# A change to a kernel

A Trainium2 kernel in Tile for eight cores. Each change is traced through the code before it is run; then its result is given, and at the end why.

## The inputs

From the reference program:

~~~python
kernel_name = 'mk_flamingo_gated_d1_seqx_r8_05314f'
~~~

The reference program's inputs, by name, type and shape, before any split over the cores:

~~~text
x: bfloat16 [8, 56, 128]
ctx_1024: bfloat16 [8, 1500, 128]
g_xattn: bfloat16 [1]
g_ffn: bfloat16 [1]
L0_xattn_w_q: bfloat16 [128, 1024]
L0_xattn_w_k: bfloat16 [128, 1024]
L0_xattn_w_v: bfloat16 [128, 1024]
L0_xattn_w_o: bfloat16 [1024, 128]
L0_ffn_router_w: bfloat16 [128, 14]
L0_ffn_rms_w: bfloat16 [14, 128]
L0_ffn_w1: bfloat16 [14, 128, 256]
L0_ffn_w2: bfloat16 [14, 256, 128]
L0_ffn_rms_w_s: bfloat16 [2, 128]
L0_ffn_w1_s: bfloat16 [2, 128, 256]
L0_ffn_w2_s: bfloat16 [2, 256, 128]
~~~

## The kernel

This version passes the check below.

~~~python
import concourse.bass as bass
import concourse.tile as tile
from concourse import mybir
F32 = mybir.dt.float32
BF16 = mybir.dt.bfloat16
ACT = mybir.ActivationFunctionType
ALU = mybir.AluOpType
AX = mybir.AxisListType
T = 56
D = 128
E_R = 14
E_S = 2
EPS_LN = 1e-5
EPS_RMS = 1.1920929e-07
EPS_GATE = 1e-9
def input_shard_spec():
    core = ("core_a", "core_b", "hbm")
    return {"x": (core, None, None), "ctx_1024": (core, None, None)}
def kernel(tc, ins, outs):
    nc = tc.nc
    with nc.allow_low_precision(reason="bf16 operands of matmuls"):
        _body(tc, nc, ins, outs[0])
def _body(tc, nc, ins, out):
    with tc.sbuf_pool(name="sb", bufs=1) as sb, tc.psum_pool(name="ps", bufs=1) as ps:
        def st(shape, dt, name):
            return sb.tile(shape, dt, name=name)
        x = st([T, D], BF16, "x")
        ctx = st([T, D], BF16, "ctx")
        wq = st([D, 1024], BF16, "wq")
        wk = st([D, 1024], BF16, "wk")
        wv = st([D, 1024], BF16, "wv")
        wo = st([D, 8, D], BF16, "wo")
        w1 = [st([D, 4, 256], BF16, f"w1_{i}") for i in range(4)]
        w2 = [st([D, 4, 256], BF16, f"w2_{i}") for i in range(4)]
        nc.sync.dma_start(out=ctx[:], in_=ins["ctx_1024"][0, 0:T, :])
        nc.scalar.dma_start(out=x[:], in_=ins["x"][0, :, :])
        nc.sync.dma_start(out=wk[:], in_=ins["L0_xattn_w_k"][:, :])
        nc.scalar.dma_start(out=wq[:], in_=ins["L0_xattn_w_q"][:, :])
        nc.sync.dma_start(out=wv[:], in_=ins["L0_xattn_w_v"][:, :])
        nc.sync.dma_start(out=wo[:], in_=ins["L0_xattn_w_o"][:, :].rearrange("(c p) d -> p c d", p=D))
        W1, W2 = ins["L0_ffn_w1"], ins["L0_ffn_w2"]
        W1S, W2S = ins["L0_ffn_w1_s"], ins["L0_ffn_w2_s"]
        def load_w1(i):
            if i == 0:
                nc.sync.dma_start(out=w1[0][:, 0:2], in_=W1S[:, :, :].rearrange("e d f -> d e f"))
                nc.sync.dma_start(out=w1[0][:, 2:4], in_=W1[0:2, :, :].rearrange("e d f -> d e f"))
            else:
                a = 4 * i - 2
                nc.sync.dma_start(out=w1[i][:], in_=W1[a:a + 4, :, :].rearrange("e d f -> d e f"))
        def load_w2(i):
            if i == 0:
                nc.sync.dma_start(out=w2[0][:, 0:2], in_=W2S[:, :, :].rearrange("e (p c) d -> p e (c d)", c=2))
                nc.sync.dma_start(out=w2[0][:, 2:4], in_=W2[0:2, :, :].rearrange("e (p c) d -> p e (c d)", c=2))
            else:
                a = 4 * i - 2
                nc.sync.dma_start(out=w2[i][:], in_=W2[a:a + 4, :, :].rearrange("e (p c) d -> p e (c d)", c=2))
        for i in range(4):
            load_w1(i)
        for i in range(4):
            load_w2(i)
        rmsw = st([16, D], BF16, "rmsw")
        rw = st([D, E_R], BF16, "rw")
        gb = st([T, 2], BF16, "gb")
        nc.gpsimd.dma_start(out=rmsw[0:2, :], in_=ins["L0_ffn_rms_w_s"][:, :])
        nc.gpsimd.dma_start(out=rmsw[2:16, :], in_=ins["L0_ffn_rms_w"][:, :])
        nc.gpsimd.dma_start(out=rw[:], in_=ins["L0_ffn_router_w"][:, :])
        nc.gpsimd.dma_start(out=gb[:, 0:1], in_=ins["g_xattn"][:].unsqueeze(0).to_broadcast([T, 1]))
        nc.gpsimd.dma_start(out=gb[:, 1:2], in_=ins["g_ffn"][:].unsqueeze(0).to_broadcast([T, 1]))
        ident = st([D, D], BF16, "ident")
        nc.gpsimd.memset(ident[:], 0.0)
        nc.gpsimd.affine_select(out=ident[:], in_=ident[:], compare_op=ALU.not_equal, fill=1.0,
                                base=0, pattern=[[-1, D]], channel_multiplier=1)
        i56 = ident[0:T, 0:T]
        i100 = st([T, T], BF16, "i100")
        nc.vector.tensor_scalar(i100[:], i56, 100.0, None, ALU.mult)
        mask = st([T, 2, 64], BF16, "mask")
        nc.gpsimd.memset(mask[:], 0.0)
        nc.gpsimd.affine_select(out=mask[:], in_=mask[:], compare_op=ALU.is_ge, fill=-100.0,
                                base=0, pattern=[[0, 2], [-1, 64]], channel_multiplier=1)
        bones = st([D, 2], BF16, "bones")
        nc.vector.memset(bones[:], 0.0)
        nc.vector.memset(bones[0:T, 0:1], 1.0)
        nc.vector.memset(bones[64:64 + T, 1:2], 1.0)
        kbd = st([D, 8, 2, 64], BF16, "kbd")
        vbd = st([D, 8, 2, 64], BF16, "vbd")
        nc.gpsimd.memset(kbd[:], 0.0)
        nc.gpsimd.memset(vbd[:], 0.0)
        cst = st([T, 4], F32, "cst")
        e12 = EPS_LN * EPS_RMS / (1.0 + EPS_RMS)
        for j, v in enumerate((EPS_LN, e12, -0.5, 0.5)):
            nc.vector.memset(cst[:, j:j + 1], v)
        eps1, eps12 = cst[:, 0:1], cst[:, 1:2]
        tg = st([T, 2], F32, "tg")
        eg = st([T, 2], F32, "eg")
        nc.scalar.activation(eg[:], gb[:], ACT.Exp, scale=2.0)
        nc.vector.tensor_scalar(eg[:], eg[:], 1.0, None, ALU.add)
        nc.vector.reciprocal(eg[:], eg[:])
        nc.vector.tensor_scalar(tg[:], eg[:], -2.0, 1.0, ALU.mult, ALU.add)
        def transpose(src, n, name, cols=T):
            p = ps.tile([D, cols], BF16, name=name + "_p", tag="m")
            nc.tensor.transpose(p[:], src, ident[0:n, 0:n])
            return p
        ctp = transpose(ctx[:], T, "ct")
        ct = st([D, T], BF16, "ct")
        nc.scalar.copy(ct[:], ctp[:])
        kp = ps.tile([D, 8, T], F32, name="kp", tag="p", bufs=2)
        for p in range(8):
            nc.tensor.matmul(kp[:, p, :], wk[:, p * D:(p + 1) * D], ct[:], start=True, stop=True)
        nc.scalar.copy(kbd[0:64, :, 0, 0:T], kp[0:64])
        nc.vector.tensor_copy(kbd[64:128, :, 1, 0:T], kp[64:128])
        def stats(src, name):
            s6 = st([T, 6], F32, name + "6")
            mv = st([T, 2], F32, name + "mv")
            nc.vector.bn_stats(s6[:], src)
            nc.vector.bn_aggr(mv[:], s6[:])
            return mv
        def rsqrt(var, eps, name):
            l = st([T, 1], F32, name + "l")
            r = st([T, 1], F32, name + "r")
            nc.scalar.activation(l[:], var, ACT.Ln, bias=eps)
            nc.scalar.activation(r[:], l[:], ACT.Exp, scale=-0.5)
            return r
        mv1 = stats(x[:], "s1")
        r1 = rsqrt(mv1[:, 1:2], eps1, "r1")
        xn = st([T, D], BF16, "xn")
        nc.vector.tensor_scalar(xn[:], x[:], mv1[:, 0:1], r1[:], ALU.subtract, ALU.mult)
        xtp = transpose(xn[:], T, "xt")
        xt = st([D, T], BF16, "xt")
        nc.vector.tensor_copy(xt[:], xtp[:])
        qp = ps.tile([D, 8, T], F32, name="qp", tag="p", bufs=2)
        for p in range(8):
            nc.tensor.matmul(qp[:, p, :], wq[:, p * D:(p + 1) * D], xt[:], start=True, stop=True)
        q = st([D, 8, T], BF16, "q")
        nc.scalar.mul(q[:, 0:4], qp[:, 0:4], 0.125)
        nc.vector.tensor_scalar(q[:, 4:8], qp[:, 4:8], 0.125, None, ALU.mult)
        sA, sT = [], []
        for c in range(2):
            s = ps.tile([T, 8, T], F32, name=f"s{c}", tag="s", bufs=2)
            nc.tensor.matmul(s[:], i100[:], mask[:, 0:1, 0:T].to_broadcast([T, 8, T]), start=True, stop=False)
            sA.append(s)
            t = ps.tile([D, 4, T], F32, name=f"st{c}", tag="t", bufs=2)
            nc.tensor.matmul(t[:], mask[:].rearrange("q a k -> q (a k)"),
                             i100[:, None, :].to_broadcast([T, 4, T]), start=True, stop=False)
            sT.append(t)
        for c in range(2):
            for j in range(4):
                p = 4 * c + j
                nc.tensor.matmul(sA[c][:, 2 * j:2 * j + 2, :], q[:, p, :], kbd[:, p, :, 0:T],
                                 start=False, stop=(j == 3))
        for c in range(2):
            for j in range(4):
                p = 4 * c + j
                nc.tensor.matmul(sT[c][:, j, :], kbd[:, p], q[:, p, :], start=False, stop=False)
        vp = ps.tile([D, 8, T], F32, name="vp", tag="p", bufs=2)
        for p in range(8):
            nc.tensor.matmul(vp[:, p, :], wv[:, p * D:(p + 1) * D], ct[:], start=True, stop=True)
        nc.scalar.copy(vbd[0:64, :, 0, 0:T], vp[0:64])
        nc.scalar.copy(vbd[64:128, :, 1, 0:T], vp[64:128])
        u = st([D, 8, D], BF16, "u")
        for c in range(2):
            up = ps.tile([D, 4, D], F32, name=f"up{c}", tag="p", bufs=2)
            for j in range(4):
                nc.tensor.matmul(up[:, j, :], vbd[:, 4 * c + j], wo[:, 4 * c + j, :], start=True, stop=True)
            nc.scalar.copy(u[:, 4 * c:4 * c + 4, :], up[:])
        pn = []
        for c in range(2):
            nm = st([T, 8], BF16, f"nm{c}")
            nc.vector.tensor_reduce(nm[:], sA[c][:], axis=AX.X, op=ALU.max, negate=True)
            for j in range(8):
                b = 64 * (j % 2)
                nc.tensor.matmul(sT[c][b:b + 64, j // 2, :], nm[:, j:j + 1].to_broadcast([T, 64]), i56,
                                 start=False, stop=(j >= 6))
            e = st([D, 4, T], BF16, f"e{c}")
            nc.scalar.activation(e[:], sT[c][:], ACT.Exp)
            z = ps.tile([T, 8], F32, name=f"z{c}", tag="m")
            for j in range(4):
                nc.tensor.matmul(z[:, 2 * j:2 * j + 2], e[:, j, :], bones[:], start=True, stop=True)
            r = st([T, 8], BF16, f"r{c}")
            nc.vector.reciprocal(r[:], z[:])
            rb = ps.tile([D, 4, T], F32, name=f"rb{c}", tag="s", bufs=2)
            for j in range(8):
                b = 64 * (j % 2)
                nc.tensor.matmul(rb[b:b + 64, j // 2, :], r[:, j:j + 1].to_broadcast([T, 64]), i56,
                                 start=True, stop=True)
            w = st([D, 4, T], BF16, f"pn{c}")
            nc.vector.tensor_tensor(w[:], e[:], rb[:], ALU.mult)
            pn.append(w)
        o = ps.tile([T, D], F32, name="o", tag="o")
        for p in range(8):
            nc.tensor.matmul(o[:], pn[p // 4][:, p % 4, :], u[:, p, :], start=(p == 0), stop=(p == 7))
        x2 = st([T, D], F32, "x2")
        nc.vector.scalar_tensor_tensor(x2[:], o[:], tg[:, 0:1], x[:], ALU.mult, ALU.add)
        rtp = transpose(rmsw[:], 16, "rt", cols=16)
        rt = st([D, 16], F32, "rt")
        nc.vector.tensor_copy(rt[:], rtp[:])
        w1s = []
        for i in range(4):
            ws = st([D, 4, 256], BF16, f"w1s_{i}")
            for j in range(4):
                nc.vector.tensor_scalar(ws[:, j], w1[i][:, j], rt[:, 4 * i + j:4 * i + j + 1], None, ALU.mult)
            w1s.append(ws)
        mv2 = stats(x2[:], "s2")
        r2 = rsqrt(mv2[:, 1:2], eps12, "r2")
        vv = st([T, 2], F32, "vv")
        ratio = st([T, 1], F32, "ratio")
        nc.gpsimd.tensor_tensor(vv[:], mv2[:, 1:2].to_broadcast([T, 2]), cst[:, 0:2], ALU.add)
        nc.gpsimd.tensor_tensor(vv[:], vv[:], cst[:, 2:4], ALU.pow)
        nc.gpsimd.tensor_tensor(ratio[:], vv[:, 0:1], vv[:, 1:2], ALU.mult)
        h = st([T, D], BF16, "h")
        nc.vector.tensor_scalar(h[:], x2[:], mv2[:, 0:1], r2[:], ALU.subtract, ALU.mult)
        htp = transpose(h[:], T, "ht")
        ht = st([D, T], BF16, "ht")
        nc.vector.tensor_copy(ht[:], htp[:])
        lp = ps.tile([T, E_R], F32, name="lp", tag="m")
        nc.tensor.matmul(lp[:], ht[:], rw[:], start=True, stop=True)
        lg = st([T, E_R], F32, "lg")
        nc.vector.tensor_scalar(lg[:], lp[:], ratio[:], None, ALU.mult)
        m8 = st([T, 8], F32, "m8")
        nc.vector.max(m8[:], lg[:])
        dl = st([T, E_R], F32, "dl")
        nc.vector.tensor_scalar(dl[:], lg[:], m8[:, 0:1], 0.5, ALU.subtract, ALU.mult)
        th = st([T, E_R], F32, "th")
        nc.scalar.activation(th[:], dl[:], ACT.Tanh)
        dn = st([T, E_R], F32, "dn")
        nc.vector.tensor_scalar(dn[:], th[:], -1.0, 1.0, ALU.mult, ALU.add)
        nc.vector.reciprocal(dn[:], dn[:])
        ex = st([T, E_R], F32, "ex")
        zz = st([T, 2], F32, "zz")
        nc.vector.scalar_tensor_tensor(ex[:], th[:], 1.0, dn[:], ALU.add, ALU.mult, accum_out=zz[:, 0:1])
        me = st([T, E_R], BF16, "me")
        nc.vector.scalar_tensor_tensor(me[:], lg[:], m8[:, 1:2], ex[:], ALU.is_ge, ALU.mult, accum_out=zz[:, 1:2])
        hs = []
        for i in range(4):
            hp = ps.tile([D, 4, 2, T], F32, name=f"hp{i}", tag="p" if i < 2 else "t", bufs=2)
            for j in range(4):
                for c in range(2):
                    nc.tensor.matmul(hp[:, j, c, :], w1s[i][:, j, c::2], ht[:], start=True, stop=True)
            s = st([D, 4, 2, T], BF16, f"hs{i}")
            nc.scalar.activation(s[:], hp[:], ACT.Silu)
            hs.append(s)
        op2 = ps.tile([T, 2, D], F32, name="op2", tag="o")
        for e in range(2):
            for c in range(2):
                nc.tensor.matmul(op2[:, 0, :], hs[0][:, e, c, :], w2[0][:, e, c * D:(c + 1) * D],
                                 start=(e + c == 0), stop=(e + c == 2))
        xs = st([T, D], F32, "xs")
        nc.vector.scalar_tensor_tensor(xs[:], op2[:, 0, :], tg[:, 1:2], x2[:], ALU.mult, ALU.add)
        rd = st([T, 1], F32, "rd")
        nc.vector.tensor_scalar(rd[:], zz[:, 0:1], EPS_GATE, zz[:, 1:2], ALU.mult, ALU.add)
        nc.vector.reciprocal(rd[:], rd[:])
        nc.vector.tensor_scalar(rd[:], rd[:], tg[:, 1:2], None, ALU.mult)
        gbc = [ps.tile([D, 8, T], F32, name=f"g{k}", tag="s", bufs=2) for k in range(2)]
        for e in range(E_R):
            nc.tensor.matmul(gbc[(e + 2) // 8][:, (e + 2) % 8, :], me[:, e:e + 1].to_broadcast([T, D]), i56,
                             start=True, stop=True)
        hg = []
        for i in range(4):
            lo = 2 if i == 0 else 0
            g = st([D, 4, 2, T], BF16, f"hg{i}")
            for c in range(2):
                nc.vector.tensor_tensor(g[:, lo:, c, :], hs[i][:, lo:, c, :],
                                        gbc[i // 2][:, 4 * (i % 2) + lo:4 * (i % 2) + 4, :], ALU.mult)
            hg.append(g)
        for e in range(2, 16):
            for c in range(2):
                nc.tensor.matmul(op2[:, 1, :], hg[e // 4][:, e % 4, c, :], w2[e // 4][:, e % 4, c * D:(c + 1) * D],
                                 start=(e == 2 and c == 0), stop=(e == 15 and c == 1))
        mine = st([T, D], BF16, "mine")
        nc.vector.scalar_tensor_tensor(mine[:], op2[:, 1, :], rd[:], xs[:], ALU.mult, ALU.add)
        every = st([T, 8, D], BF16, "every")
        with tc.collective(replica_groups=[list(range(8))], shared_outs=[every[:]], sems=1) as cc:
            (recv,) = cc.sems
            inc = cc.remote_dma_broadcast_einops(every[:], mine[:], remote_sem=recv, repeat="R p f -> S p R f")
            cc.wait_inc(recv, inc, acquire=[every[:]])
        nc.sync.dma_start(out=out[:, :, :].rearrange("r p f -> p r f"), in_=every[:])
~~~

## The check

Each version is built for the chip and then run in the instruction-level simulator with its race detector on. The run must end, and the outputs must be finite and agree with the reference within bounds. A version can fail by a data race, a semaphore race, a deadlock, NaN or inf, wrong values, a read of memory that it has not written, or a refusal by the build. The simulator fills memory that was never written with NaN and refuses most reads of bytes that still belong to an earlier tile. Tile gives a tile its slot at its first write; tiles of one tag take their slots in the order in which the code first writes them, while other ready work may be reordered; a deadlock over slots is found when the kernel is built.

## Change 1, to the kernel above

~~~diff
--- before.py
+++ after.py
@@ -6,6 +6,7 @@
 ACT = mybir.ActivationFunctionType
 ALU = mybir.AluOpType
 AX = mybir.AxisListType
+ET = mybir.EngineType
 T = 56
 D = 128
 E_R = 14
@@ -19,257 +20,324 @@
 def kernel(tc, ins, outs):
     nc = tc.nc
     with nc.allow_low_precision(reason="bf16 operands of matmuls"):
-        _body(tc, nc, ins, outs[0])
-def _body(tc, nc, ins, out):
-    with tc.sbuf_pool(name="sb", bufs=1) as sb, tc.psum_pool(name="ps", bufs=1) as ps:
-        def st(shape, dt, name):
-            return sb.tile(shape, dt, name=name)
-        x = st([T, D], BF16, "x")
-        ctx = st([T, D], BF16, "ctx")
-        wq = st([D, 1024], BF16, "wq")
-        wk = st([D, 1024], BF16, "wk")
-        wv = st([D, 1024], BF16, "wv")
-        wo = st([D, 8, D], BF16, "wo")
-        w1 = [st([D, 4, 256], BF16, f"w1_{i}") for i in range(4)]
-        w2 = [st([D, 4, 256], BF16, f"w2_{i}") for i in range(4)]
-        nc.sync.dma_start(out=ctx[:], in_=ins["ctx_1024"][0, 0:T, :])
-        nc.scalar.dma_start(out=x[:], in_=ins["x"][0, :, :])
-        nc.sync.dma_start(out=wk[:], in_=ins["L0_xattn_w_k"][:, :])
-        nc.scalar.dma_start(out=wq[:], in_=ins["L0_xattn_w_q"][:, :])
-        nc.sync.dma_start(out=wv[:], in_=ins["L0_xattn_w_v"][:, :])
-        nc.sync.dma_start(out=wo[:], in_=ins["L0_xattn_w_o"][:, :].rearrange("(c p) d -> p c d", p=D))
-        W1, W2 = ins["L0_ffn_w1"], ins["L0_ffn_w2"]
-        W1S, W2S = ins["L0_ffn_w1_s"], ins["L0_ffn_w2_s"]
-        def load_w1(i):
-            if i == 0:
-                nc.sync.dma_start(out=w1[0][:, 0:2], in_=W1S[:, :, :].rearrange("e d f -> d e f"))
-                nc.sync.dma_start(out=w1[0][:, 2:4], in_=W1[0:2, :, :].rearrange("e d f -> d e f"))
-            else:
-                a = 4 * i - 2
-                nc.sync.dma_start(out=w1[i][:], in_=W1[a:a + 4, :, :].rearrange("e d f -> d e f"))
-        def load_w2(i):
-            if i == 0:
-                nc.sync.dma_start(out=w2[0][:, 0:2], in_=W2S[:, :, :].rearrange("e (p c) d -> p e (c d)", c=2))
-                nc.sync.dma_start(out=w2[0][:, 2:4], in_=W2[0:2, :, :].rearrange("e (p c) d -> p e (c d)", c=2))
-            else:
-                a = 4 * i - 2
-                nc.sync.dma_start(out=w2[i][:], in_=W2[a:a + 4, :, :].rearrange("e (p c) d -> p e (c d)", c=2))
-        for i in range(4):
-            load_w1(i)
-        for i in range(4):
-            load_w2(i)
-        rmsw = st([16, D], BF16, "rmsw")
-        rw = st([D, E_R], BF16, "rw")
-        gb = st([T, 2], BF16, "gb")
-        nc.gpsimd.dma_start(out=rmsw[0:2, :], in_=ins["L0_ffn_rms_w_s"][:, :])
-        nc.gpsimd.dma_start(out=rmsw[2:16, :], in_=ins["L0_ffn_rms_w"][:, :])
-        nc.gpsimd.dma_start(out=rw[:], in_=ins["L0_ffn_router_w"][:, :])
-        nc.gpsimd.dma_start(out=gb[:, 0:1], in_=ins["g_xattn"][:].unsqueeze(0).to_broadcast([T, 1]))
-        nc.gpsimd.dma_start(out=gb[:, 1:2], in_=ins["g_ffn"][:].unsqueeze(0).to_broadcast([T, 1]))
-        ident = st([D, D], BF16, "ident")
-        nc.gpsimd.memset(ident[:], 0.0)
-        nc.gpsimd.affine_select(out=ident[:], in_=ident[:], compare_op=ALU.not_equal, fill=1.0,
-                                base=0, pattern=[[-1, D]], channel_multiplier=1)
-        i56 = ident[0:T, 0:T]
-        i100 = st([T, T], BF16, "i100")
-        nc.vector.tensor_scalar(i100[:], i56, 100.0, None, ALU.mult)
-        mask = st([T, 2, 64], BF16, "mask")
-        nc.gpsimd.memset(mask[:], 0.0)
-        nc.gpsimd.affine_select(out=mask[:], in_=mask[:], compare_op=ALU.is_ge, fill=-100.0,
-                                base=0, pattern=[[0, 2], [-1, 64]], channel_multiplier=1)
-        bones = st([D, 2], BF16, "bones")
-        nc.vector.memset(bones[:], 0.0)
-        nc.vector.memset(bones[0:T, 0:1], 1.0)
-        nc.vector.memset(bones[64:64 + T, 1:2], 1.0)
-        kbd = st([D, 8, 2, 64], BF16, "kbd")
-        vbd = st([D, 8, 2, 64], BF16, "vbd")
-        nc.gpsimd.memset(kbd[:], 0.0)
-        nc.gpsimd.memset(vbd[:], 0.0)
-        cst = st([T, 4], F32, "cst")
-        e12 = EPS_LN * EPS_RMS / (1.0 + EPS_RMS)
-        for j, v in enumerate((EPS_LN, e12, -0.5, 0.5)):
-            nc.vector.memset(cst[:, j:j + 1], v)
-        eps1, eps12 = cst[:, 0:1], cst[:, 1:2]
-        tg = st([T, 2], F32, "tg")
-        eg = st([T, 2], F32, "eg")
-        nc.scalar.activation(eg[:], gb[:], ACT.Exp, scale=2.0)
-        nc.vector.tensor_scalar(eg[:], eg[:], 1.0, None, ALU.add)
-        nc.vector.reciprocal(eg[:], eg[:])
-        nc.vector.tensor_scalar(tg[:], eg[:], -2.0, 1.0, ALU.mult, ALU.add)
-        def transpose(src, n, name, cols=T):
-            p = ps.tile([D, cols], BF16, name=name + "_p", tag="m")
-            nc.tensor.transpose(p[:], src, ident[0:n, 0:n])
-            return p
-        ctp = transpose(ctx[:], T, "ct")
-        ct = st([D, T], BF16, "ct")
-        nc.scalar.copy(ct[:], ctp[:])
-        kp = ps.tile([D, 8, T], F32, name="kp", tag="p", bufs=2)
-        for p in range(8):
-            nc.tensor.matmul(kp[:, p, :], wk[:, p * D:(p + 1) * D], ct[:], start=True, stop=True)
-        nc.scalar.copy(kbd[0:64, :, 0, 0:T], kp[0:64])
-        nc.vector.tensor_copy(kbd[64:128, :, 1, 0:T], kp[64:128])
-        def stats(src, name):
-            s6 = st([T, 6], F32, name + "6")
-            mv = st([T, 2], F32, name + "mv")
-            nc.vector.bn_stats(s6[:], src)
-            nc.vector.bn_aggr(mv[:], s6[:])
-            return mv
-        def rsqrt(var, eps, name):
-            l = st([T, 1], F32, name + "l")
-            r = st([T, 1], F32, name + "r")
-            nc.scalar.activation(l[:], var, ACT.Ln, bias=eps)
-            nc.scalar.activation(r[:], l[:], ACT.Exp, scale=-0.5)
-            return r
-        mv1 = stats(x[:], "s1")
-        r1 = rsqrt(mv1[:, 1:2], eps1, "r1")
-        xn = st([T, D], BF16, "xn")
-        nc.vector.tensor_scalar(xn[:], x[:], mv1[:, 0:1], r1[:], ALU.subtract, ALU.mult)
-        xtp = transpose(xn[:], T, "xt")
-        xt = st([D, T], BF16, "xt")
-        nc.vector.tensor_copy(xt[:], xtp[:])
-        qp = ps.tile([D, 8, T], F32, name="qp", tag="p", bufs=2)
-        for p in range(8):
-            nc.tensor.matmul(qp[:, p, :], wq[:, p * D:(p + 1) * D], xt[:], start=True, stop=True)
-        q = st([D, 8, T], BF16, "q")
-        nc.scalar.mul(q[:, 0:4], qp[:, 0:4], 0.125)
-        nc.vector.tensor_scalar(q[:, 4:8], qp[:, 4:8], 0.125, None, ALU.mult)
-        sA, sT = [], []
+        with tc.sbuf_pool(name="sb", bufs=1) as sb, tc.psum_pool(name="ps", bufs=1) as ps:
+            with tc.manual_schedule(engines={ET.PE, ET.Activation, ET.DVE, ET.SP}):
+                _body(tc, nc, ins, outs[0], sb, ps)
+def _body(tc, nc, ins, out, sb, ps):
+    def st(shape, dt, name):
+        return sb.tile(shape, dt, name=name)
+    V, S, G, PE = nc.vector, nc.scalar, nc.gpsimd, nc.tensor
+    x = st([T, D], BF16, "x")
+    ctx = st([T, D], BF16, "ctx")
+    wq = [st([D, 512], BF16, f"wq{c}") for c in range(2)]
+    wk = [st([D, 512], BF16, f"wk{c}") for c in range(2)]
+    wv = st([D, 1024], BF16, "wv")
+    wo = st([D, 8, D], BF16, "wo")
+    w1 = [st([D, 4, 256], BF16, f"w1_{i}") for i in range(4)]
+    w2 = [st([D, 4, 256], BF16, f"w2_{i}") for i in range(4)]
+    W1, W2 = ins["L0_ffn_w1"], ins["L0_ffn_w2"]
+    W1S, W2S = ins["L0_ffn_w1_s"], ins["L0_ffn_w2_s"]
+    nc.sync.dma_start(out=x[:], in_=ins["x"][0, :, :])
+    nc.sync.dma_start(out=ctx[:], in_=ins["ctx_1024"][0, 0:T, :])
+    for c in range(2):
+        cs = slice(512 * c, 512 * c + 512)
+        nc.sync.dma_start(out=wq[c][:], in_=ins["L0_xattn_w_q"][:, cs])
+        nc.sync.dma_start(out=wk[c][:], in_=ins["L0_xattn_w_k"][:, cs])
+    nc.sync.dma_start(out=wv[:], in_=ins["L0_xattn_w_v"][:, :])
+    nc.sync.dma_start(out=wo[:], in_=ins["L0_xattn_w_o"][:, :].rearrange("(c p) d -> p c d", p=D))
+    for i in range(4):
+        if i == 0:
+            nc.sync.dma_start(out=w1[0][:, 0:2], in_=W1S[:, :, :].rearrange("e d f -> d e f"))
+            nc.sync.dma_start(out=w1[0][:, 2:4], in_=W1[0:2, :, :].rearrange("e d f -> d e f"))
+        else:
+            a = 4 * i - 2
+            nc.sync.dma_start(out=w1[i][:], in_=W1[a:a + 4, :, :].rearrange("e d f -> d e f"))
+    for i in range(4):
+        if i == 0:
+            nc.sync.dma_start(out=w2[0][:, 0:2], in_=W2S[:, :, :].rearrange("e (p c) d -> p e (c d)", c=2))
+            nc.sync.dma_start(out=w2[0][:, 2:4], in_=W2[0:2, :, :].rearrange("e (p c) d -> p e (c d)", c=2))
+        else:
+            a = 4 * i - 2
+            nc.sync.dma_start(out=w2[i][:], in_=W2[a:a + 4, :, :].rearrange("e (p c) d -> p e (c d)", c=2))
+    S.preload_act_table_set("natural_log_exp_and_others")
+    identf = st([D, D], F32, "identf")
+    G.memset(identf[:], 0.0)
+    G.affine_select(out=identf[:], in_=identf[:], compare_op=ALU.not_equal, fill=1.0,
+                    base=0, pattern=[[-1, D]], channel_multiplier=1)
+    rmsw = st([16, D], BF16, "rmsw")
+    rw = st([D, E_R], BF16, "rw")
+    gb = st([T, 2], BF16, "gb")
+    G.dma_start(out=gb[:, 0:1], in_=ins["g_xattn"][:].unsqueeze(0).to_broadcast([T, 1]))
+    G.dma_start(out=gb[:, 1:2], in_=ins["g_ffn"][:].unsqueeze(0).to_broadcast([T, 1]))
+    mask = st([T, 2, 64], BF16, "mask")
+    G.memset(mask[:], 0.0)
+    G.affine_select(out=mask[:], in_=mask[:], compare_op=ALU.is_ge, fill=-100.0,
+                    base=0, pattern=[[0, 2], [-1, 64]], channel_multiplier=1)
+    G.dma_start(out=rmsw[0:2, :], in_=ins["L0_ffn_rms_w_s"][:, :])
+    G.dma_start(out=rmsw[2:16, :], in_=ins["L0_ffn_rms_w"][:, :])
+    G.dma_start(out=rw[:], in_=ins["L0_ffn_router_w"][:, :])
+    cst = st([T, 4], F32, "cst")
+    e12 = EPS_LN * EPS_RMS / (1.0 + EPS_RMS)
+    for j, v in enumerate((EPS_LN, e12)):
+        V.memset(cst[:, j:j + 1], v)
+    eps1, eps12 = cst[:, 0:1], cst[:, 1:2]
+    bones = st([D, 2], BF16, "bones")
+    V.memset(bones[:], 0.0)
+    V.memset(bones[0:64, 0:1], 1.0)
+    V.memset(bones[64:128, 1:2], 1.0)
+    kz = [st([D, 4, 64], BF16, f"k{c}") for c in range(2)]
+    vbd = st([D, 8, 2, 64], BF16, "vbd")
+    for c in range(2):
+        V.memset(kz[c][:].rearrange("p a b -> p (a b)").bitcast(F32), 0.0)
+    ident = st([D, D], BF16, "ident")
+    V.tensor_copy(ident[:], identf[:])
+    i56 = ident[0:T, 0:T]
+    i56f = identf[0:T, 0:T]
+    i8f = st([T, T], F32, "i8f")
+    V.tensor_scalar(i8f[:], i56f, 0.125, None, ALU.mult)
+    i100 = st([T, T], BF16, "i100")
+    V.tensor_scalar(i100[:], i56f, 100.0, None, ALU.mult)
+    V.memset(vbd[:].rearrange("p a b c -> p (a b c)").bitcast(F32), 0.0)
+    def stats(src, name):
+        s6 = st([T, 6], F32, name + "6")
+        mv = st([T, 2], F32, name + "mv")
+        V.bn_stats(s6[:], src)
+        V.bn_aggr(mv[:], s6[:])
+        return mv
+    def rsqrt(var, eps, name):
+        l = st([T, 1], F32, name + "l")
+        r = st([T, 1], F32, name + "r")
+        S.activation(l[:], var, ACT.Ln, bias=eps)
+        S.activation(r[:], l[:], ACT.Exp, scale=-0.5)
+        return r
+    def mtile(shape, dt, name, bufs=2):
+        return ps.tile(shape, dt, name=name, tag="m", bufs=bufs)
+    mv1 = stats(x[:], "s1")
+    xc = st([T, D], BF16, "xc")
+    V.tensor_scalar(xc[:], x[:], mv1[:, 0:1], None, ALU.subtract)
+    r1 = rsqrt(mv1[:, 1:2], eps1, "r1")
+    ctp = mtile([D, T], BF16, "ctp")
+    PE.transpose(ctp[:], ctx[:], i56)
+    ct = st([D, T], BF16, "ct")
+    S.copy(ct[:], ctp[:])
+    xtp = mtile([D, T], BF16, "xtp")
+    PE.transpose(xtp[:], xc[:], i56)
+    xt = st([D, T], BF16, "xt")
+    V.tensor_copy(xt[:], xtp[:])
+    rbp = mtile([D, T], F32, "rbp")
+    PE.matmul(rbp[:], r1[:].to_broadcast([T, D]), i8f[:], start=True, stop=True)
+    rbs = st([D, T], F32, "rbs")
+    V.tensor_copy(rbs[:], rbp[:])
+    sA, sT = [], []
+    for c in range(2):
+        s = ps.tile([T, 8, T], F32, name=f"s{c}", tag="s", bufs=2)
+        sA.append(s)
+        t = ps.tile([D, 4, T], F32, name=f"st{c}", tag="t", bufs=2)
+        sT.append(t)
+    def masks(c):
+        PE.matmul(sA[c][:], i100[:], mask[:, 0:1, 0:T].to_broadcast([T, 8, T]), start=True, stop=False)
+        PE.matmul(sT[c][:], mask[:].rearrange("q a k -> q (a k)"),
+                  i100[:, None, :].to_broadcast([T, 4, T]), start=True, stop=False)
+    masks(0)
+    masks(1)
+    q = [st([D, 4, T], BF16, f"q{c}") for c in range(2)]
+    def proj(c):
+        qp = ps.tile([D, 4, T], F32, name=f"qp{c}", tag="p", bufs=2)
+        for p in range(4):
+            PE.matmul(qp[:, p, :], wq[c][:, p * D:(p + 1) * D], xt[:], start=True, stop=True)
+        V.tensor_tensor(q[c][:], qp[:], rbs[:, None, :].to_broadcast([D, 4, T]), ALU.mult)
+        kp = ps.tile([D, 4, T], F32, name=f"kp{c}", tag="p", bufs=2)
+        for p in range(4):
+            PE.matmul(kp[:, p, :], wk[c][:, p * D:(p + 1) * D], ct[:], start=True, stop=True)
+        S.copy(kz[c][:, :, 0:T], kp[:])
+    def scores(c):
+        for a in range(2):
+            for p in range(4):
+                h = slice(64 * a, 64 * a + 64)
+                PE.matmul(sA[c][:, 2 * p + a, :], q[c][h, p, :], kz[c][h, p, 0:T],
+                          start=False, stop=(p == 3 and a == 1))
+    def scores_t(c):
+        for a in range(2):
+            for p in range(4):
+                h = slice(64 * a, 64 * a + 64)
+                PE.matmul(sT[c][h, p, :], kz[c][h, p, :], q[c][h, p, :], start=False, stop=False)
+    nm, e, pn = [None] * 2, [None] * 2, [None] * 2
+    def negmax(c):
+        nm[c] = st([T, 8], BF16, f"nm{c}")
+        V.tensor_reduce(nm[c][:], sA[c][:], axis=AX.X, op=ALU.max, negate=True)
+    def add_max(c):
+        for a in range(2):
+            for p in range(4):
+                PE.matmul(sT[c][64 * a:64 * a + 64, p, :], nm[c][:, 2 * p + a:2 * p + a + 1].to_broadcast([T, 64]),
+                          i56, start=False, stop=(p == 3))
+    def expo(c):
+        e[c] = st([D, 4, T], BF16, f"e{c}")
+        S.activation(e[c][:], sT[c][:], ACT.Exp)
+    def norm1(c):
+        z = mtile([T, 8], F32, f"z{c}")
+        for j in range(4):
+            PE.matmul(z[:, 2 * j:2 * j + 2], e[c][:, j, :], bones[:], start=True, stop=True)
+        r = st([T, 8], BF16, f"r{c}")
+        V.reciprocal(r[:], z[:])
+        return r
+    def norm2(c, r):
+        rb = ps.tile([D, 4, T], F32, name=f"rb{c}", tag="s", bufs=2)
+        for a in range(2):
+            for p in range(4):
+                PE.matmul(rb[64 * a:64 * a + 64, p, :], r[:, 2 * p + a:2 * p + a + 1].to_broadcast([T, 64]), i56,
+                          start=True, stop=True)
+        pn[c] = st([D, 4, T], BF16, f"pn{c}")
+        V.tensor_tensor(pn[c][:], e[c][:], rb[:], ALU.mult)
+    proj(0)
+    proj(1)
+    scores(0)
+    negmax(0)
+    scores_t(0)
+    scores(1)
+    negmax(1)
+    scores_t(1)
+    add_max(0)
+    expo(0)
+    vp = ps.tile([D, 8, T], F32, name="vp", tag="p", bufs=2)
+    for p in range(8):
+        PE.matmul(vp[:, p, :], wv[:, p * D:(p + 1) * D], ct[:], start=True, stop=True)
+    add_max(1)
+    expo(1)
+    r_0 = norm1(0)
+    norm2(0, r_0)
+    tg = st([T, 2], F32, "tg")
+    eg = st([T, 2], F32, "eg")
+    S.copy(vbd[0:64, :, 0, 0:T], vp[0:64])
+    S.copy(vbd[64:128, :, 1, 0:T], vp[64:128])
+    S.activation(eg[:], gb[:], ACT.Exp, scale=2.0)
+    r_1 = norm1(1)
+    norm2(1, r_1)
+    V.tensor_scalar(eg[:], eg[:], 1.0, None, ALU.add)
+    V.reciprocal(eg[:], eg[:])
+    V.tensor_scalar(tg[:], eg[:], -2.0, 1.0, ALU.mult, ALU.add)
+    u = st([D, 8, D], BF16, "u")
+    for c in range(2):
+        up = ps.tile([D, 4, D], F32, name=f"up{c}", tag="p", bufs=2)
+        for j in range(4):
+            PE.matmul(up[:, j, :], vbd[:, 4 * c + j], wo[:, 4 * c + j, :], start=True, stop=True)
+        if c == 0:
+            S.copy(u[:, 0:4, :], up[:])
+        else:
+            V.tensor_copy(u[:, 4:8, :], up[:])
+    o = ps.tile([T, D], F32, name="o", tag="s", bufs=2)
+    for p in range(8):
+        PE.matmul(o[:], pn[p // 4][:, p % 4, :], u[:, p, :], start=(p == 0), stop=(p == 7))
+    x2 = st([T, D], F32, "x2")
+    V.scalar_tensor_tensor(x2[:], o[:], tg[:, 0:1], x[:], ALU.mult, ALU.add)
+    rtp = mtile([D, 16], BF16, "rtp")
+    PE.transpose(rtp[:], rmsw[:], ident[0:16, 0:16])
+    rt = st([D, 16], BF16, "rt")
+    S.copy(rt[:], rtp[:])
+    rwx = st([D, 16, T], BF16, "rwx")
+    G.tensor_copy(rwx[:], rt[:].unsqueeze(2).to_broadcast([D, 16, T]))
+    mv2 = stats(x2[:], "s2")
+    xc2 = st([T, D], BF16, "xc2")
+    V.tensor_scalar(xc2[:], x2[:], mv2[:, 0:1], None, ALU.subtract)
+    rb_ = rsqrt(mv2[:, 1:2], eps12, "r2b")
+    htp = mtile([D, T], BF16, "htp")
+    PE.transpose(htp[:], xc2[:], i56)
+    rbp2 = mtile([D, T], F32, "rbp2")
+    PE.matmul(rbp2[:], rb_[:].to_broadcast([T, D]), i56f, start=True, stop=True)
+    ra_ = rsqrt(mv2[:, 1:2], eps1, "r2a")
+    S.preload_act_table_set("silu_and_others")
+    xct = st([D, T], BF16, "xct")
+    V.tensor_copy(xct[:], htp[:])
+    ht = st([D, T], BF16, "ht")
+    V.tensor_tensor(ht[:], xct[:], rbp2[:], ALU.mult)
+    ys = st([D, 16, T], BF16, "ys")
+    def scale_y(i):
+        V.tensor_tensor(ys[:, 4 * i:4 * i + 4, :], ht[:, None, :].to_broadcast([D, 4, T]),
+                        rwx[:, 4 * i:4 * i + 4, :], ALU.mult)
+    scale_y(0)
+    lp = mtile([T, E_R], F32, "lp")
+    PE.matmul(lp[:], xct[:], rw[:], start=True, stop=True)
+    m8 = st([T, 8], F32, "m8")
+    V.max(m8[:], lp[:])
+    scale_y(1)
+    mid = st([T, 1], F32, "mid")
+    V.tensor_scalar(mid[:], m8[:, 0:1], m8[:, 1:2], -0.5, ALU.add, ALU.mult)
+    bm = st([T, 1], F32, "bm")
+    V.tensor_scalar(bm[:], mid[:], ra_[:], None, ALU.mult)
+    sel = st([T, E_R], F32, "sel")
+    V.tensor_scalar(sel[:], lp[:], m8[:, 1:2], None, ALU.is_ge)
+    dl = st([T, E_R], F32, "dl")
+    V.tensor_scalar(dl[:], lp[:], m8[:, 0:1], ra_[:], ALU.subtract, ALU.mult)
+    scale_y(2)
+    scale_y(3)
+    uu = st([T, E_R], F32, "uu")
+    S.activation(uu[:], lp[:], ACT.Tanh, bias=bm[:], scale=ra_[:])
+    th = st([T, E_R], F32, "th")
+    S.activation(th[:], dl[:], ACT.Tanh, scale=0.5)
+    me = st([T, E_R], BF16, "me")
+    V.scalar_tensor_tensor(me[:], uu[:], 1.0, sel[:], ALU.add, ALU.mult)
+    hs = []
+    def ffn1(i):
+        hp = ps.tile([D, 4, 2, T], F32, name=f"hp{i}", tag="p" if i < 2 else "t", bufs=2)
+        for j in range(4):
+            for c in range(2):
+                PE.matmul(hp[:, j, c, :], w1[i][:, j, c::2], ys[:, 4 * i + j, :], start=True, stop=True)
+        s = st([D, 4, 2, T], BF16, f"hs{i}")
+        S.activation(s[:], hp[:], ACT.Silu)
+        hs.append(s)
+    gbc = [ps.tile([D, 8, T], F32, name=f"g{k}", tag="s", bufs=2) for k in range(2)]
+    def gates(k):
+        for ex_ in range(2, 16):
+            if ex_ // 8 == k:
+                PE.matmul(gbc[k][:, ex_ % 8, :], me[:, ex_ - 2:ex_ - 1].to_broadcast([T, D]), i56,
+                          start=True, stop=True)
+    ffn1(0)
+    ffn1(1)
+    gates(0)
+    ffn1(2)
+    gates(1)
+    ffn1(3)
+    op2 = ps.tile([T, 2, D], F32, name="op2", tag="m", bufs=2)
+    for ex_ in range(2):
         for c in range(2):
-            s = ps.tile([T, 8, T], F32, name=f"s{c}", tag="s", bufs=2)
-            nc.tensor.matmul(s[:], i100[:], mask[:, 0:1, 0:T].to_broadcast([T, 8, T]), start=True, stop=False)
-            sA.append(s)
-            t = ps.tile([D, 4, T], F32, name=f"st{c}", tag="t", bufs=2)
-            nc.tensor.matmul(t[:], mask[:].rearrange("q a k -> q (a k)"),
-                             i100[:, None, :].to_broadcast([T, 4, T]), start=True, stop=False)
-            sT.append(t)
+            PE.matmul(op2[:, 0, :], hs[0][:, ex_, c, :], w2[0][:, ex_, c * D:(c + 1) * D],
+                      start=(ex_ + c == 0), stop=(ex_ + c == 2))
+    dn = st([T, E_R], F32, "dn")
+    V.tensor_scalar(dn[:], th[:], -1.0, 1.0, ALU.mult, ALU.add)
+    hg = []
+    def gate(i):
+        lo = 2 if i == 0 else 0
+        g = st([D, 4, 2, T], BF16, f"hg{i}")
+        gsrc = gbc[i // 2][:, 4 * (i % 2) + lo:4 * (i % 2) + 4, :]
+        V.tensor_tensor(g[:, lo:], hs[i][:, lo:],
+                        gsrc.unsqueeze(2).to_broadcast([D, 4 - lo, 2, T]), ALU.mult)
+        hg.append(g)
+    gate(0)
+    V.reciprocal(dn[:], dn[:])
+    gate(1)
+    ex = st([T, E_R], F32, "ex")
+    zz = st([T, 2], F32, "zz")
+    V.scalar_tensor_tensor(ex[:], th[:], 1.0, dn[:], ALU.add, ALU.mult, accum_out=zz[:, 0:1])
+    gate(2)
+    junk = st([T, E_R], F32, "junk")
+    V.scalar_tensor_tensor(junk[:], ex[:], 1.0, sel[:], ALU.mult, ALU.mult, accum_out=zz[:, 1:2])
+    xs = st([T, D], F32, "xs")
+    V.scalar_tensor_tensor(xs[:], op2[:, 0, :], tg[:, 1:2], x2[:], ALU.mult, ALU.add)
+    gate(3)
+    rd = st([T, 1], F32, "rd")
+    V.tensor_scalar(rd[:], zz[:, 0:1], EPS_GATE, zz[:, 1:2], ALU.mult, ALU.add)
+    V.reciprocal(rd[:], rd[:])
+    rn = st([T, 1], F32, "rn")
+    V.tensor_scalar(rn[:], zz[:, 1:2], tg[:, 1:2], 0.5, ALU.mult, ALU.mult)
+    V.tensor_scalar(rd[:], rd[:], rn[:], None, ALU.mult)
+    for ex_ in range(2, 16):
         for c in range(2):
-            for j in range(4):
-                p = 4 * c + j
-                nc.tensor.matmul(sA[c][:, 2 * j:2 * j + 2, :], q[:, p, :], kbd[:, p, :, 0:T],
-                                 start=False, stop=(j == 3))
-        for c in range(2):
-            for j in range(4):
-                p = 4 * c + j
-                nc.tensor.matmul(sT[c][:, j, :], kbd[:, p], q[:, p, :], start=False, stop=False)
-        vp = ps.tile([D, 8, T], F32, name="vp", tag="p", bufs=2)
-        for p in range(8):
-            nc.tensor.matmul(vp[:, p, :], wv[:, p * D:(p + 1) * D], ct[:], start=True, stop=True)
-        nc.scalar.copy(vbd[0:64, :, 0, 0:T], vp[0:64])
-        nc.scalar.copy(vbd[64:128, :, 1, 0:T], vp[64:128])
-        u = st([D, 8, D], BF16, "u")
-        for c in range(2):
-            up = ps.tile([D, 4, D], F32, name=f"up{c}", tag="p", bufs=2)
-            for j in range(4):
-                nc.tensor.matmul(up[:, j, :], vbd[:, 4 * c + j], wo[:, 4 * c + j, :], start=True, stop=True)
-            nc.scalar.copy(u[:, 4 * c:4 * c + 4, :], up[:])
-        pn = []
-        for c in range(2):
-            nm = st([T, 8], BF16, f"nm{c}")
-            nc.vector.tensor_reduce(nm[:], sA[c][:], axis=AX.X, op=ALU.max, negate=True)
-            for j in range(8):
-                b = 64 * (j % 2)
-                nc.tensor.matmul(sT[c][b:b + 64, j // 2, :], nm[:, j:j + 1].to_broadcast([T, 64]), i56,
-                                 start=False, stop=(j >= 6))
-            e = st([D, 4, T], BF16, f"e{c}")
-            nc.scalar.activation(e[:], sT[c][:], ACT.Exp)
-            z = ps.tile([T, 8], F32, name=f"z{c}", tag="m")
-            for j in range(4):
-                nc.tensor.matmul(z[:, 2 * j:2 * j + 2], e[:, j, :], bones[:], start=True, stop=True)
-            r = st([T, 8], BF16, f"r{c}")
-            nc.vector.reciprocal(r[:], z[:])
-            rb = ps.tile([D, 4, T], F32, name=f"rb{c}", tag="s", bufs=2)
-            for j in range(8):
-                b = 64 * (j % 2)
-                nc.tensor.matmul(rb[b:b + 64, j // 2, :], r[:, j:j + 1].to_broadcast([T, 64]), i56,
-                                 start=True, stop=True)
-            w = st([D, 4, T], BF16, f"pn{c}")
-            nc.vector.tensor_tensor(w[:], e[:], rb[:], ALU.mult)
-            pn.append(w)
-        o = ps.tile([T, D], F32, name="o", tag="o")
-        for p in range(8):
-            nc.tensor.matmul(o[:], pn[p // 4][:, p % 4, :], u[:, p, :], start=(p == 0), stop=(p == 7))
-        x2 = st([T, D], F32, "x2")
-        nc.vector.scalar_tensor_tensor(x2[:], o[:], tg[:, 0:1], x[:], ALU.mult, ALU.add)
-        rtp = transpose(rmsw[:], 16, "rt", cols=16)
-        rt = st([D, 16], F32, "rt")
-        nc.vector.tensor_copy(rt[:], rtp[:])
-        w1s = []
-        for i in range(4):
-            ws = st([D, 4, 256], BF16, f"w1s_{i}")
-            for j in range(4):
-                nc.vector.tensor_scalar(ws[:, j], w1[i][:, j], rt[:, 4 * i + j:4 * i + j + 1], None, ALU.mult)
-            w1s.append(ws)
-        mv2 = stats(x2[:], "s2")
-        r2 = rsqrt(mv2[:, 1:2], eps12, "r2")
-        vv = st([T, 2], F32, "vv")
-        ratio = st([T, 1], F32, "ratio")
-        nc.gpsimd.tensor_tensor(vv[:], mv2[:, 1:2].to_broadcast([T, 2]), cst[:, 0:2], ALU.add)
-        nc.gpsimd.tensor_tensor(vv[:], vv[:], cst[:, 2:4], ALU.pow)
-        nc.gpsimd.tensor_tensor(ratio[:], vv[:, 0:1], vv[:, 1:2], ALU.mult)
-        h = st([T, D], BF16, "h")
-        nc.vector.tensor_scalar(h[:], x2[:], mv2[:, 0:1], r2[:], ALU.subtract, ALU.mult)
-        htp = transpose(h[:], T, "ht")
-        ht = st([D, T], BF16, "ht")
-        nc.vector.tensor_copy(ht[:], htp[:])
-        lp = ps.tile([T, E_R], F32, name="lp", tag="m")
-        nc.tensor.matmul(lp[:], ht[:], rw[:], start=True, stop=True)
-        lg = st([T, E_R], F32, "lg")
-        nc.vector.tensor_scalar(lg[:], lp[:], ratio[:], None, ALU.mult)
-        m8 = st([T, 8], F32, "m8")
-        nc.vector.max(m8[:], lg[:])
-        dl = st([T, E_R], F32, "dl")
-        nc.vector.tensor_scalar(dl[:], lg[:], m8[:, 0:1], 0.5, ALU.subtract, ALU.mult)
-        th = st([T, E_R], F32, "th")
-        nc.scalar.activation(th[:], dl[:], ACT.Tanh)
-        dn = st([T, E_R], F32, "dn")
-        nc.vector.tensor_scalar(dn[:], th[:], -1.0, 1.0, ALU.mult, ALU.add)
-        nc.vector.reciprocal(dn[:], dn[:])
-        ex = st([T, E_R], F32, "ex")
-        zz = st([T, 2], F32, "zz")
-        nc.vector.scalar_tensor_tensor(ex[:], th[:], 1.0, dn[:], ALU.add, ALU.mult, accum_out=zz[:, 0:1])
-        me = st([T, E_R], BF16, "me")
-        nc.vector.scalar_tensor_tensor(me[:], lg[:], m8[:, 1:2], ex[:], ALU.is_ge, ALU.mult, accum_out=zz[:, 1:2])
-        hs = []
-        for i in range(4):
-            hp = ps.tile([D, 4, 2, T], F32, name=f"hp{i}", tag="p" if i < 2 else "t", bufs=2)
-            for j in range(4):
-                for c in range(2):
-                    nc.tensor.matmul(hp[:, j, c, :], w1s[i][:, j, c::2], ht[:], start=True, stop=True)
-            s = st([D, 4, 2, T], BF16, f"hs{i}")
-            nc.scalar.activation(s[:], hp[:], ACT.Silu)
-            hs.append(s)
-        op2 = ps.tile([T, 2, D], F32, name="op2", tag="o")
-        for e in range(2):
-            for c in range(2):
-                nc.tensor.matmul(op2[:, 0, :], hs[0][:, e, c, :], w2[0][:, e, c * D:(c + 1) * D],
-                                 start=(e + c == 0), stop=(e + c == 2))
-        xs = st([T, D], F32, "xs")
-        nc.vector.scalar_tensor_tensor(xs[:], op2[:, 0, :], tg[:, 1:2], x2[:], ALU.mult, ALU.add)
-        rd = st([T, 1], F32, "rd")
-        nc.vector.tensor_scalar(rd[:], zz[:, 0:1], EPS_GATE, zz[:, 1:2], ALU.mult, ALU.add)
-        nc.vector.reciprocal(rd[:], rd[:])
-        nc.vector.tensor_scalar(rd[:], rd[:], tg[:, 1:2], None, ALU.mult)
-        gbc = [ps.tile([D, 8, T], F32, name=f"g{k}", tag="s", bufs=2) for k in range(2)]
-        for e in range(E_R):
-            nc.tensor.matmul(gbc[(e + 2) // 8][:, (e + 2) % 8, :], me[:, e:e + 1].to_broadcast([T, D]), i56,
-                             start=True, stop=True)
-        hg = []
-        for i in range(4):
-            lo = 2 if i == 0 else 0
-            g = st([D, 4, 2, T], BF16, f"hg{i}")
-            for c in range(2):
-                nc.vector.tensor_tensor(g[:, lo:, c, :], hs[i][:, lo:, c, :],
-                                        gbc[i // 2][:, 4 * (i % 2) + lo:4 * (i % 2) + 4, :], ALU.mult)
-            hg.append(g)
-        for e in range(2, 16):
-            for c in range(2):
-                nc.tensor.matmul(op2[:, 1, :], hg[e // 4][:, e % 4, c, :], w2[e // 4][:, e % 4, c * D:(c + 1) * D],
-                                 start=(e == 2 and c == 0), stop=(e == 15 and c == 1))
-        mine = st([T, D], BF16, "mine")
-        nc.vector.scalar_tensor_tensor(mine[:], op2[:, 1, :], rd[:], xs[:], ALU.mult, ALU.add)
-        every = st([T, 8, D], BF16, "every")
-        with tc.collective(replica_groups=[list(range(8))], shared_outs=[every[:]], sems=1) as cc:
-            (recv,) = cc.sems
-            inc = cc.remote_dma_broadcast_einops(every[:], mine[:], remote_sem=recv, repeat="R p f -> S p R f")
-            cc.wait_inc(recv, inc, acquire=[every[:]])
-        nc.sync.dma_start(out=out[:, :, :].rearrange("r p f -> p r f"), in_=every[:])
+            PE.matmul(op2[:, 1, :], hg[ex_ // 4][:, ex_ % 4, c, :], w2[ex_ // 4][:, ex_ % 4, c * D:(c + 1) * D],
+                      start=(ex_ == 2 and c == 0), stop=(ex_ == 15 and c == 1))
+    mine = st([T, D], BF16, "mine")
+    V.scalar_tensor_tensor(mine[:], op2[:, 1, :], rd[:], xs[:], ALU.mult, ALU.add)
+    every = st([T, 8, D], BF16, "every")
+    with tc.collective(replica_groups=[list(range(8))], shared_outs=[every[:]], sems=1) as cc:
+        (recv,) = cc.sems
+        inc = cc.remote_dma_broadcast_einops(every[:], mine[:], remote_sem=recv, repeat="R p f -> S p R f")
+        cc.wait_inc(recv, inc, acquire=[every[:]])
+    nc.sync.dma_start(out=out[:, :, :].rearrange("r p f -> p r f"), in_=every[:])
~~~

### Trace

1. Hunks, in order.
 - `ET` is added, and `tc.manual_schedule(engines={ET.PE, ET.Activation, ET.DVE, ET.SP})` wraps the body.
 - `wq` and `wk` are split into halves of 512 columns.
 - `identf`, `i8f` and `rbs` are new F32 tiles. `bones` widens to 64 rows per half, and `kz` replaces the block-diagonal `kbd`.
 - LayerNorm scaling moves behind the transpose, through `rbp` and `rbp2`.
 - `scores`, `scores_t` and `add_max` become loops over `a`, then `p`.
 - Tags are now m, p, s, t, each `bufs=2`; tag o is gone.
 - The FFN scales `ys` instead of `w1`. The router works on raw `lp` with `ra_`. The gate uses `uu`, and `rd` is rebuilt.

2. PSUM space. Four tags of two slots make 8 banks. The largest tile is `up`, 4 × 128 × 4 = 2048 bytes, one bank. `s` is 8 × 56 × 4 = 1792 and `hp` is 4 × 2 × 56 × 4 = 1792. It all fits.

3. Can program order deadlock over slots?
 - Tag m runs ctp, xtp, rbp, z0, z1, rtp, htp, rbp2, lp, op2. rbp waits for `S.copy(ct[:], ctp[:])`, which needs nothing later than r1. rbp2 waits for `S.copy(rt[:], rtp[:])`, earlier on ScalarE than the second rsqrt. op2 waits for `ht`.
 - Tag p runs qp0, kp0, qp1, kp1, vp, up0, up1, hp0, hp1. vp waits for `q[1]`. up1 waits for the two `vbd` copies, which sit behind `expo(1)`; that needs `add_max(1)`, which PE issues before up1.
 - Tag s runs s0, s1, rb0, rb1, o, g0, g1. rb0 waits for `negmax(0)`, o for `pn[0]`, g0 for `pn[1]`, g1 for `x2`.
 - Tag t runs st0, st1, hp2, hp3, which wait on the two exponentials.
 Every wait points backwards, so no cycle appears.

4. Cross-engine order. `scale_y(0)` needs `rwx` from GpSimd, which needs `rt` from ScalarE, which needs `rtp` from PE; PE issues it right after `o`. `tg` is formed on VectorE before `x2`. `gate(0)` needs `me`, written earlier on VectorE, and `hs[0]`. Each reader has a writer ahead of it.

5. Operands. `rbp` multiplies F32 `r1` by F32 `i8f`, so the dtypes match, and gives r1[t]/8 on all 128 partitions. `q[c]` takes `qp` from PSUM and `rbs` from SBUF, so only one tensor input is in PSUM. The F32 bitcasts cover 256 and 1024 bf16 elements, both even. The set names given to `preload_act_table_set` cannot be checked in full: the Trainium skill names no silu set, though nothing printed makes this a fault.

6. Are the padded keys harmless now that `bones` covers 64 rows? For k = 56 to 63 and q up to 55 the mask holds -100, so the added term is -10000 and Exp gives 0. Columns 56 to 63 of `kz` are zeroed by the memset. The denominator is unchanged.

7. Router algebra. `lp` is raw and `ra_` is (var + EPS_LN)^-0.5, which equals the former product of `r2` and `ratio`. `bm` is -ra(m0+m1)/2, so `uu` + 1 is twice the two-way softmax weight of each selected expert. `rn` carries the 0.5 and zz1, and `rd` carries 1/(eps·zz0 + zz1). The product agrees with the former gate. `ys` carries the rms weights that `w1s` held; index 4i+j is kept.

8. Accumulation bits. `masks(c)` starts the whole of `sA[c]` and `sT[c]`; later matmuls use `start=False`. The bits are set on every column that scores address. That is sound for queue-ordered writes.

9. Row tiles in `scores`. Formerly `q[:, p, :]` against `kbd[:, p, :, 0:T]` had K = 128, so every matmul took all rows of the array. Now `h = slice(64 * a, 64 * a + 64)`, and the operands are `q[c][h, p, :]` and `kz[c][h, p, 0:T]`. With c = 0:
 - a = 0, p = 0 to 3: rows 0–63, output `sA[0][:, 0]`, 2, 4, 6.
 - a = 1, p = 0 to 3: rows 64–127, output `sA[0][:, 1]`, 3, 5, 7.
 Each output starts at partition 0 and covers 56 partitions, so quadrants 0 and 1 of s0's one bank. The fourth matmul (a=0, p=3) and the fifth (a=1, p=0) are adjacent on PE, use disjoint row groups, and write the same bank and quadrants, 56 columns each.

10. Does anything order the fourth and fifth? No other engine's result lies between them, and `q[0]` and `kz[0]` are both ready before the loop. Tile gives two TensorE instructions queue order only. The Trainium skill's PSUM page says different row tiles may not access one bank at the same time, that software must order them, and that such writes into one bank × quadrant raise a collision, at four or more columns. The TensorE page has MATMULs complete in program order, but also has tiles of distinct row groups run concurrently with starts about 4 ns apart, so completion order does not keep their writes apart. Disjoint columns do not help, since the hazard is by bank and quadrant. This suspicion follows through to a conflict.

11. `scores(1)` repeats it in s1's bank. `scores_t` also changes row tile in one bank, but its outputs are at partitions 0–63 and 64–127, different quadrants; by the measured rule that is milder. `add_max(0)` returns to rows 0–63 on st0 only after `scores(1)` and `scores_t(1)`.

12. The tail is brief. op2 column 0 is finished before column 1 starts, and its read by `xs` is kept off PE's writes of that bank by Tile. The collective is unchanged.

13. Weighing. Slots, order, values and initialisation close. The one fault standing is the pair of row tiles writing s0's bank in `scores(0)`, met mid-attention on any schedule, because PE's order is fixed by the code. The forecast is a PSUM bank conflict reported as a data race; the remaining doubt is whether the detector holds row tiles to that rule.

Verdict before the run: it fails with a data race (chance of passing: 17 in 100).

### Result

The version failed with a data race.

~~~text
concourse.bass_interp.WorkerRaceCondition: Worker process crashed during simulation: 1 (exit code 1), 2 (exit code 1), 3 (exit code 1), 4 (exit code 1), 5 (exit code 1), 6 (exit code 1), 7 (exit code 1), 8 (exit code 1)
Worker 1 raised bass_rust.PsumBankConflict: PSUM bank conflict (core 0): PE WRITE(s0_196) and the earlier PE WRITE(s0_196) both use PSUM bank 2, partitions 0-31, and nothing orders them: the earlier instruction is PE instruction #53 and engine PE is only synchronized with PE instructions through #29. PSUM collision: two Tensor Engine matmuls from different row tiles (stationary operands at SBUF partitions 0 and 64, tiling mode 64x64) write the same PSUM bank quadrant (partitions 0-55 and 0-55) without ordering. The PE array runs different row tiles of one tiling mode concurrently; on trn2 this [cut]
Prior Instruction I-233 :  PE Matmult out=[dt.float32@s0_196_set+336:[[448, 56], [1, 56]]] in=[dt.bfloat16@k0_162_set+192:[[256, 64], [1, 56]], dt.bfloat16@q0_204_set+168:[[224, 64], [1, 56]]] start_tensor_calc=False stop_tensor_calc=False tile_size=(64, 64) tile_position=(0, 0) ldweights=False  layer=timed_kernel
Current Instruction I-234 :  PE Matmult out=[dt.float32@s0_196_set+56:[[448, 56], [1, 56]]] in=[dt.bfloat16@k0_162_set+16384:[[256, 64], [1, 56]], dt.bfloat16@q0_204_set+14336:[[224, 64], [1, 56]]] start_tensor_calc=False stop_tensor_calc=False tile_size=(64, 64) tile_position=(64, 0) ldweights=False  layer=timed_kernel
Prior Instruction Traceback:
File "kernel.py", line 25, in kernel
_body(tc, nc, ins, outs[0], sb, ps)
File "kernel.py", line 193, in _body
scores(0)
File "kernel.py", line 157, in scores
PE.matmul(sA[c][:, 2 * p + a, :], q[c][h, p, :], kz[c][h, p, 0:T],
~~~

## Trying a fix

Steps 9 and 10 found it: I-233 and I-234, row tiles 0 and 64, both write s0_196, bank 2; sync reaches only #29. Each row tile needs its own bank. Step 11's `add_max` is likewise unordered against `scores_t` on partitions 64-127, so `scores_t` must precede the awaited `scores`.

~~~diff
--- before.py
+++ after.py
@@ -151,10 +151,10 @@
             PE.matmul(kp[:, p, :], wk[c][:, p * D:(p + 1) * D], ct[:], start=True, stop=True)
         S.copy(kz[c][:, :, 0:T], kp[:])
-    def scores(c):
-        for a in range(2):
+    def scores(a):
+        for c in range(2):
             for p in range(4):
                 h = slice(64 * a, 64 * a + 64)
-                PE.matmul(sA[c][:, 2 * p + a, :], q[c][h, p, :], kz[c][h, p, 0:T],
-                          start=False, stop=(p == 3 and a == 1))
+                PE.matmul(sA[a][:, 4 * c + p, :], q[c][h, p, :], kz[c][h, p, 0:T],
+                          start=False, stop=(p == 3 and c == 1))
     def scores_t(c):
         for a in range(2):
@@ -169,5 +169,5 @@
         for a in range(2):
             for p in range(4):
-                PE.matmul(sT[c][64 * a:64 * a + 64, p, :], nm[c][:, 2 * p + a:2 * p + a + 1].to_broadcast([T, 64]),
+                PE.matmul(sT[c][64 * a:64 * a + 64, p, :], nm[a][:, 4 * c + p:4 * c + p + 1].to_broadcast([T, 64]),
                           i56, start=False, stop=(p == 3))
     def expo(c):
@@ -191,10 +191,10 @@
     proj(0)
     proj(1)
+    scores_t(0)
+    scores_t(1)
     scores(0)
     negmax(0)
-    scores_t(0)
     scores(1)
     negmax(1)
-    scores_t(1)
     add_max(0)
     expo(0)
~~~

Bank s0 now takes scores from rows 0-63 only and s1 from rows 64-127; the mask writes precede the waits on `q`. `add_max` waits for both `nm` tiles, hence for `scores`, issued after every `scores_t`. No bank is added. The new risk is the remapped head index: column 4c+p of parity a meets `sT[c]` at half a, which agrees. A later fault in the untested tail may still show. Chance of passing: 82 in 100.

The patched version passed the check.

The pass confirms that with one row tile of `scores` per bank the bank conflict is gone and the values agree; the patched version was not run on a chip. It cures the fault. "Each row tile needs its own bank" is too strict: separate quadrants, a wait that orders the second row tile's writes after the first's, or matmuls over all 128 rows would also do. No run tested the `scores_t` move alone. `negmax(0)` now also waits for `q[1]` and `kz[1]`.

## Why change 1 failed

The rule stands in the message and on the Trainium skill's PSUM page: different row tiles may not access one bank at the same time, software must order them, and neither disjoint columns nor queue order is enough. Before the change the zeros of the block-diagonal `kbd` let every score matmul take all 128 rows, so no two row tiles existed.

A chip would be harmed: that page measured error 1004 at four or more columns, and these write 56 (not run on a chip).

The trace in hindsight. The forecast was right, and steps 9 and 10 decided it. Step 13's doubt, whether the detector holds row tiles to that rule, is settled by the message. Step 11's second place, the same loop for `scores(1)` in s1's bank, was not reached by the failing run; the patched version lacks it, since each bank now takes scores from one row tile. Step 11 also leaves `add_max(0)` at its place in the queue, and step 13 counts one fault only: by the code, `nm[0]` waits for `scores(0)`, issued before `scores_t(0)`, so nothing ordered `add_max(0)` behind that call on partitions 64–127. No run showed this. Step 5 left the set names open; the patch does not touch the two `preload_act_table_set` calls, so the pass shows that this check accepts them. The slot and value checks of steps 3, 6 and 7 are in keeping with the pass.

To carry over. When a change splits a full-height matmul into partition halves, check which bank and quadrants each half writes: two row tiles of one tiling mode writing one bank quadrant need an explicit order between them, whatever columns they use and however they are queued.
